# A change to a kernel

A Trainium2 kernel in raw Bass. Each change is traced through the code before it is run; then its result is given, and at the end why.

## The kernel

This version passes the check below. Parts that the changes do not touch are left out, as marked.

~~~python
import concourse.bass as bass
from concourse import mybir
from contextlib import ExitStack
H = 2
BLK = 64
NB = 7
CH = NB * BLK
TAIL = (NB - 1) * BLK
MOVES = 2 * H
C = 64
# ... lines 11 to 16 stand in the diff
ITERS = 5
EPS_W = 1e-5
EPS_LN = 1e-5
SLOT2 = [0, 1, 0, 1, 0, 1, 2]
SLOT3 = [0, 1, 2, 0, 1, 2, 3]
NX = 4
ROUTE_GEXP = 3
OUTSIDE = 16384.0
def hybrid_kernel(nc, x, g0, b0, g1, b1v, rw, w1, b1, w2, b2, k_eye, k_fold, k_group, k_block, k_band,
                  k_rank, k_sel, out):
    f32, bf16, f32r = mybir.dt.float32, mybir.dt.bfloat16, mybir.dt.float32r
    ALU, ACT, AX = mybir.AluOpType, mybir.ActivationFunctionType, mybir.AxisListType
    IMGS, HH, WW, _ = x.shape
    NP = IMGS // H
    TOK = HH * WW
    CPI = TOK // CH
    G = NP * CPI
    N = IMGS * TOK
    PTOK = H * TOK // 128
# ... lines 36 to 45 left out
    with ctx:
        def sb(name, shape, dt=f32):
            return ctx.enter_context(nc.sbuf_tensor(name, shape, dt))
        def pb(name, shape):
            return ctx.enter_context(nc.psum_tensor(name, shape, f32))
# ... lines 51 to 57 stand in the diff
        selector = sb("selector", [128, H * 4 * 128], bf16)
        outside = sb("outside", [KEYS, 4 * H * BLK], bf16)
# ... lines 60 to 66 stand in the diff
        w1_lo = sb("w1_lo", [128, E * C], f32r)
# ... lines 68 to 74 stand in the diff
        logits = sb("logits", [128, NB * CPI, E])
        def carve(at, shape, dt=f32, rows=128, base=arena, size=ARENA):
            n = 1
            for d in shape:
                n *= d
            cols = n if dt != bf16 else (n + 1) // 2
            assert at[0] + cols <= size, (at, n)
            view = base[0:rows, at[0]:at[0] + cols]
            at[0] += cols
            if dt != f32:
                view = view.bitcast(dt)
            if len(shape) == 2:
                view = view.rearrange("p (a b) -> p a b", a=shape[0])
            if len(shape) == 3:
                view = view.rearrange("p (a b c) -> p a b c", a=shape[0], b=shape[1])
            return view
        x1 = carve([0], [NX, PTOK * C], base=resid, size=G * CH)
        at = [4 * CH]
        colsum = carve(at, [NP, C])
        colsum2 = carve(at, [2, C])
        gram = carve(at, [C])
        srow = carve(at, [C])
        scol = carve(at, [1])
        outer = carve(at, [C])
        psig = carve(at, [2, C])
        pq = carve(at, [2, C])
        p15 = carve(at, [C])
        covd = carve(at, [C])
        small1 = carve(at, [16])
# ... lines 104 to 111 stand in the diff
        block = carve(at, [64])
        gam0 = carve(at, [C], rows=64)
        at = [0]
        x2 = carve(at, [4, CH])
        keys_t = carve(at, [7, CH + 2 * WIN])
        qry = carve(at, [3, NB, H * BLK])
        at = [ARENA - 3 * NB * CPI * E]
        pick = carve(at, [3, NB * CPI * E]).rearrange("p k (t e) -> p k t e", e=E)
        at3 = [0]
        tn_in = carve(at3, [2, H * CH], rows=64)
        hid = carve(at3, [2, H * CH])
        gated = carve(at3, [2, H * CH])
# ... lines 124 to 145 stand in the diff
        p2 = pb("p2", [128, 512])
        p34 = pb("p34", [128, 2, 512])
        p56 = pb("p56", [128, 2, 512])
        p7 = pb("p7", [128, 512])
        s_const, s_weights, s_x1 = sem("consts_in"), sem("weights_in"), [sem(f"x1_in{i}") for i in range(NX)]
        s_x1p = {n: [sem(f"x1_piece_in{n}_{i}") for i in range(3)] for n in (0, NP - 1)}
        s_zero, s_prep, s_prep_pool = sem("zeroed"), sem("prep_done"), sem("prep_pool")
        s_gram, s_colsum = sem("gram_done"), sem("colsum_done")
        s_cd, s_cp, s_ca = sem("chain_dve"), sem("chain_pe"), sem("chain_act")
        s_x2 = [sem(f"x2_in{i}") for i in range(7)]
        s_xt, s_xts, s_y, s_ys, s_yb = sem("xt"), sem("xt_copied"), sem("y"), sem("y_copied"), sem("yb")
        s_v, s_w, s_ln, s_r, s_n = sem("norm_steps"), sem("norm_var"), sem("norm_log"), sem("norm_rsqrt"), sem("norm_newton")
# ... lines 158 to 165 stand in the diff
        s_ti = [sem(f"tn_in{i}") for i in range(2)]
        s_hi, s_lo, s_cs, s_cpt = sem("tn_hi"), sem("tn_lo"), sem("comb_steps"), sem("comb_parts")
        s_ct, s_cts, s_ctd = sem("comb_t"), sem("comb_t_copied"), sem("comb_t_doubled")
        s_h, s_g, s_c, s_gm = sem("hidden"), sem("gelu"), sem("weights_spread"), sem("gated")
        s_l2, s_y3s, s_tt, s_fin = sem("second_layer"), sem("expert_sum_copied"), sem("back_t"), sem("fin")
        s_out = [sem(f"stored{i}") for i in range(2)]
        def wait(eng, s, n):
            if not isinstance(n, int) or n > 0:
                eng.wait_ge(s, n)
        def walk(eng, step, period, chunks, skew, after=lambda c: None):
# ... lines 176 to 189 left out
        def prv(c, d):
            return (c - d) % CPI
        def norms(has):
            lo = 0 if has(0) else 1 if has(3) else 2
            hi = 3 if has(4) else 2 if has(3) else 1
            return lo, hi
        def route_image(g, c):
            im = g // 7 - (1 if c == 6 else 2)
            return im if 0 <= im < NP - 1 and c != 5 else None
        blk = ctx.enter_context(nc.Block())
        @blk.sync
        def _(sp):
            def load(n):
                pieces = PIECES if n in s_x1p else [(0, PTOK * C)]
                for k, (lo, hi) in enumerate(pieces):
                    sp.dma_start(x1[:, n % NX, lo:hi], x_pairs[n][:, lo:hi])\
                      .then_inc(s_x1[n % NX] if k == len(pieces) - 1 else s_x1p[n][k], 16)
            for n in range(NX):
# ... lines 208 to 219 stand in the diff
                load(n)
            def step(g, c, has):
                if has(0):
                    wait(sp, s_xt, g - 2)
                    for tile, tokens in pieces(x_tokens, g, x2[:, SLOT3[c], :]):
                        sp.dma_start(tile, tokens).then_inc(s_x2[c], 16)
            walk(sp, step, 7, G, 0)
            sp.wait_ge(s_xt, G)
            def step3(g, c, has):
                if has(0):
                    wait(sp, s_hi, g - 1)
                    wait(sp, s_lo, g - 1)
                    sp.dma_start(tn_in[:, c, :].rearrange("p (h n) -> p h n", h=H),
                                 spill[g].rearrange("(h p) n -> p h n", h=H)).then_inc(s_ti[c], 16)
                if has(2):
                    wait(sp, s_fin, g - 1)
                    for tile, tokens in pieces(out_tokens, g - 2, fin[:, c, :]):
                        sp.dma_start(tokens, tile).then_inc(s_out[c], 16)
            for c in range(2):
                sp.wait_ge(s_sp[c], 16)
                step3(c, c, lambda d: d == 0)
            for k in range(3):
                spilled = sum(1 for c in range(7) if SLOT2[c] == k) * NP
                sp.wait_ge(s_sp[k], 16 * spilled)
            sp.wait_ge(s_s, G)
# ... lines 245 to 249 left out
            for c in range(2):
                sp.wait_ge(s_out[c], 16 * MOVES * (G // 2))
        @blk.gpsimd
        def _(pool):
            v = nc.gpsimd
            for dst, src in ((w1_f[0:64, :].rearrange("d (e f) -> d e f", e=E), w1.rearrange("e d f -> d e f")),
                             (w1_f[64:128, :].rearrange("d (e f) -> d e f", e=E), w1.rearrange("e d f -> d e f")),
                             (w2_s[:, :, :], w2.rearrange("(j e) f d -> (e f) j d", e=2)),
                             (b1_s[:, :], b1.rearrange("(j e) f -> (e f) j", e=2))):
# ... lines 259 to 264 stand in the diff
            v.memset(white[:, :, :], 0.0)
            v.memset(ones, 1.0)
            v.memset(v_s[:, :, :, :], 1.0).then_inc(s_zero, 1)
            pool.wait_ge(s_zero, 1)
            for h in range(H):
                pool.dma_start(router[64 * h:64 * h + 64, h, :], rw.rearrange("e c -> c e"),
# ... lines 271 to 291 stand in the diff
                v.tensor_copy(b2_p[r:r + 64, k, :], bias_p[r:r + 64, p, 0:H * C]).then_inc(s_prep_pool, 1)
                n += 1
                pool.wait_ge(s_prep_pool, n)
# ... lines 295 to 301 stand in the diff
            v.memset(qry, 0.0)
            v.memset(keys_t[:, 0, 0:WIN], 0.0)
            v.memset(keys_t[:, 6, WIN + CH:], 0.0).then_inc(s_zero, 1)
            def step(g, c, has):
# ... lines 306 to 312 stand in the diff
                    sl = SLOT2[cq]
                    wait(pool, s_t, q + 1)
# ... lines 315 to 321 stand in the diff
                    wait(pool, s_tn, q + 1)
                    v.tensor_tensor(resid[:, bass.ds(q * CH, CH)], t_s[:, sl].rearrange("p b c -> p (b c)"),
                                    tn_s[:, sl].rearrange("p b c -> p (b c)"), ALU.add).then_inc(s_res, 1)
            def after(c):
                if c == 2:
                    pool.wait_ge(s_s, G)
                    v.memset(ct_s, 0.0)
                    v.memset(cparts, 0.0).then_inc(s_zero, 1)
            walk(pool, step, 7, G, 5, after)
        @blk.scalar
# ... lines 332 to 338 stand in the diff
            act.wait_ge(s_ca, 2)
            a.activation(small1[0:64, 4:5], small1[0:64, 3:4], ACT.Exp, scale=-0.5).then_inc(s_ca, 1)
            act.wait_ge(s_cd, 4)
            def step(g, c, has):
                if has(0):
                    wait(act, s_xt, g + 1)
                    wait(act, s_y, g)
                    a.activation(xt_s[:, :], p01[:, 0, 0:CH], ACT.Identity, bias=neg_mean[:, :]).then_inc(s_xts, 1)
                if has(6):
                    q, cq = g - 6, prv(c, 6)
                    wait(act, s_l, q + 1)
                    if cq == 0:
                        before = q // 7 - 1 if isinstance(q, int) else cur["period"] - 1
                        if not isinstance(before, int) or before >= 0:
                            wait(act, s_top, before * 17 + 1)
                    a.activation(logits[:, cq * NB:(cq + 1) * NB, :], p2[:, CH:CH + NB * E].rearrange("p (b e) -> p b e", b=NB),
# ... lines 355 to 362 stand in the diff
                    wait(act, s_s, q - 1)
                    if isinstance(q, int) and q == 0:
                        act.wait_ge(s_zero, 2)
                    if cq < 6:
                        a.activation(keys_t[:, cq + 1, 0:WIN], p2[:, CH - WIN:CH], ACT.Copy)
                    if cq > 0:
                        a.activation(keys_t[:, cq - 1, WIN + CH:], p2[:, 0:WIN], ACT.Copy)
                    a.activation(keys_t[:, cq, WIN:WIN + CH], p2[:, 0:CH], ACT.Copy).then_inc(s_kts, 1)
                    for h in range(H):
                        r = slice(64 * h, 64 * h + 64)
                        last = a.activation(qry[r, SLOT2[cq], :, 64 * h:64 * h + 64], p2[r, 0:CH].rearrange("p (b q) -> p b q", b=NB), ACT.Copy)
                    last.then_inc(s_xnts, 1)
                if has(3):
# ... lines 376 to 382 stand in the diff
                    wait(act, s_vt, q + 1)
                    wait(act, s_o, q)
                    a.activation(v_s[:, :, :, 0:C].rearrange("p b h c -> p (b h) c"),
                                 p56[0:KEYS].rearrange("p a (n c) -> p (a n) c", c=C)[:, 0:NB * H, :], ACT.Copy).then_inc(s_vs, 1)
                if has(5):
                    q, sl = g - 5, SLOT2[prv(c, 5)]
                    wait(act, s_tnt, q + 1)
                    wait(act, s_l, q - 1)
                    if not isinstance(q, int) or q >= 2:
                        uses = sum(1 for k in range(prv(c, 5)) if SLOT2[k] == sl)
                        per = sum(1 for k in range(7) if SLOT2[k] == sl)
                        image = q // 7 if isinstance(q, int) else cur["i"](prv(c, 5))
                        wait(act, s_sp[sl], 16 * (image * per + uses))
                    a.activation(tnt_s[:, sl, :], p01[:, 0, 0:CH], ACT.Copy).then_inc(s_tnts, 1)
                    wait(act, s_tnts, q + 1)
                    act.dma_start(spill[q], tnt_s[:, sl, :]).then_inc(s_sp[sl], 16)
                im = image_routed(g, c)
                if c == ROUTE_GEXP and im is not None:
                    wait(act, s_gap, im + 1)
                    a.activation(top[:, 3, :], top[:, 2, :], ACT.Exp).then_inc(s_gexp, 1)
                lo, hi = norms(has)
                if lo < hi:
                    wait(act, s_w, g + 1)
                    a.activation(sm[:, 6, lo:hi, :], sm[:, 4, lo:hi, :], ACT.Ln, scale=1.0 / C).then_inc(s_ln, 1)
                    wait(act, s_ln, g + 1)
                    a.activation(sm[:, 7, lo:hi, :], sm[:, 6, lo:hi, :], ACT.Exp, scale=-0.5).then_inc(s_r, 1)
# ... lines 409 to 429 left out
            def double(g, c):
                wait(act, s_cts, g + 1)
                wait(act, s_l2, 4 * (g - 1))
                a.activation(ct_s[H * CP:, c, :], ct_s[0:H * CP, c, :], ACT.Copy).then_inc(s_ctd, 1)
            def high(g, c, n):
                wait(act, s_ti[c], 16 * n)
                wait(act, s_h, 4 * (g - 1))
                a.activation(thl[0:64, c], tn_in[:, c].rearrange("p (h n) -> p h n", h=H), ACT.Copy).then_inc(s_hi, 1)
            def step3(g, c, has, i, first=0):
# ... lines 439 to 441 left out
                if has(1):
                    wait(act, s_l2, 4 * g)
                    wait(act, s_tt, g - 1)
                    a.activation(y3, p2[:, 0:CH], ACT.Copy).then_inc(s_y3s, 1)
# ... lines 446 to 452 left out
            for c in range(7):
                step(G + c, c, lambda d, c=c: d > c)
                if c == 3:
                    act.wait_ge(s_t2, G)
                    high(0, 0, 1)
                    a.preload_act_table_set("gelu_and_others")
                if c == 4:
                    act.wait_ge(s_zero, 3)
# ... lines 461 to 476 left out
        def _(dve):
            v = nc.vector
            n_cd = [0]
            def link(ins):
                n_cd[0] += 1
                ins.then_inc(s_cd, 1)
                dve.wait_ge(s_cd, n_cd[0])
            for n in range(NP):
                if n in s_x1p:
                    for k in range(3):
                        dve.wait_ge(s_x1p[n][k], 16)
                dve.wait_ge(s_x1[n % NX], 16 * (n // NX + 1))
                v.tensor_reduce(colsum[:, n, :], x1[:, n % NX, :].rearrange("p (t c) -> p c t", c=C), AX.X, ALU.add).then_inc(s_colsum, 1)
            dve.wait_ge(s_colsum, NP)
# ... lines 491 to 496 stand in the diff
            v.tensor_copy(gram[0:64], p34[0:64, 0, 0:C])
            link(v.tensor_copy(gram[64:128], p34[64:128, 0, C:2 * C]))
            dve.wait_ge(s_cp, 1)
            v.tensor_copy(scol, p2[:, C:C + 1])
            link(v.tensor_copy(srow, p2[:, 0:C]))
            v.tensor_scalar(neg_mean[:, :], scol, -1.0 / N, None, ALU.mult)
            link(v.tensor_scalar(outer, srow, scol, -1.0 / N, ALU.mult, ALU.mult))
            link(v.tensor_tensor(outer, outer, p2[:, 2 * C:3 * C], ALU.add))
            link(v.tensor_tensor(outer, outer, block, ALU.mult))
# ... lines 506 to 514 left out
            for it in range(ITERS - 1):
                dve.wait_ge(s_cp, 3 + 2 * it)
                v.tensor_scalar(p15[0:64], psig[0:64, 0, :], 1.5, None, ALU.mult)
                link(v.tensor_copy(pq[0:64].rearrange("p a b -> p (a b)"), p2[0:64, 0:2 * C]))
                dve.wait_ge(s_cp, 4 + 2 * it)
                link(v.scalar_tensor_tensor(psig[0:64, 0, :], p7[0:64, 0:C], -0.5, p15[0:64], ALU.mult, ALU.add))
            dve.wait_ge(s_ca, 3)
            link(v.tensor_tensor(small1[0:64, 5:6], small1[0:64, 0:1], small1[0:64, 4:5], ALU.mult))
            link(v.scalar_tensor_tensor(small1[0:64, 6:7], small1[0:64, 5:6], -0.5, small1[0:64, 4:5], ALU.mult, ALU.mult))
            link(v.scalar_tensor_tensor(small1[0:64, 7:8], small1[0:64, 6:7], 1.5, small1[0:64, 4:5], ALU.add, ALU.mult))
            link(v.tensor_scalar(rmat[0:64], psig[0:64, 0, :], small1[0:64, 7:8], None, ALU.mult))
# ... lines 526 to 534 stand in the diff
                    wait(dve, s_gexp, im + 1)
                else:
                    wait(dve, s_top, im * 17 + (k + 1 if k < 12 else k))
                val = pick[:, 2]
                r = 0 if k < 6 else 1
                def over_e(x):
                    return x.unsqueeze(2).to_broadcast([128, T, E])
                if k in (0, 6):
                    ins = v.tensor_reduce(top[:, r, :], val, AX.X, ALU.max)
                if k in (1, 7):
                    ins = v.tensor_tensor(pick[:, r], val, over_e(top[:, r, :]), ALU.is_equal)
                if k in (2, 8):
                    ins = v.tensor_tensor(pick[:, r], pick[:, r], rank[:, :].unsqueeze(1).to_broadcast([128, T, E]), ALU.mult)
                if k in (3, 9):
                    ins = v.tensor_reduce(top[:, 4, :], pick[:, r], AX.X, ALU.max)
                if k in (4, 10):
                    ins = v.tensor_tensor(pick[:, r], pick[:, r], over_e(top[:, 4, :]), ALU.is_equal)
                if k == 5:
                    ins = v.scalar_tensor_tensor(val, pick[:, 0], -1e30, val, ALU.mult, ALU.add)
                if k == 11:
                    v.tensor_tensor(top[:, 2, :], top[:, 1, :], top[:, 0, :], ALU.subtract).then_inc(s_gap, 1)
                    return
                if k == 12:
                    ins = v.tensor_scalar(top[:, 0, :], top[:, 3, :], 1.0, None, ALU.add)
                if k == 13:
                    ins = v.reciprocal(top[:, 1, :], top[:, 0, :])
                if k == 14:
                    ins = v.tensor_tensor(top[:, 2, :], top[:, 3, :], top[:, 1, :], ALU.mult)
                if k == 15:
                    ins = v.tensor_tensor(pick[:, 0], pick[:, 0], over_e(top[:, 1, :]), ALU.mult)
# ... lines 565 to 605 stand in the diff
                routed = None if im is None or c == 5 else 3 * ((c + 1) % 7)
                if routed is not None:
                    route(im, routed)
                    route(im, routed + 1)
                if has(6) and prv(c, 6) == 6:
                    wait(dve, s_ls, g - 5)
                    v.tensor_copy(pick[:, 2], logits[:, :, :]).then_inc(s_top, 1)
                if lo < hi:
                    wait(dve, s_r, g + 1)
                    v.tensor_tensor(sm[:, 8, lo:hi, :], sm[:, 4, lo:hi, :], sm[:, 7, lo:hi, :], ALU.mult).then_inc(s_n, 1)
                    wait(dve, s_n, g * 3 + 1)
                    v.scalar_tensor_tensor(sm[:, 8, lo:hi, :], sm[:, 8, lo:hi, :], -0.5 / C, sm[:, 7, lo:hi, :], ALU.mult, ALU.mult).then_inc(s_n, 1)
                    wait(dve, s_n, g * 3 + 2)
                    v.scalar_tensor_tensor(sm[:, 9, lo:hi, :], sm[:, 8, lo:hi, :], 1.5, sm[:, 7, lo:hi, :], ALU.add, ALU.mult).then_inc(s_n, 1)
# ... lines 620 to 628 stand in the diff
                    for b in range(NB):
                        last = v.scalar_tensor_tensor(t_s[:, sl3, b, :], o_s[:, b, 0:C], sm[:, 9, 1, b:b + 1], gam1[:, :],
                                                      ALU.mult, ALU.mult)
                    last.then_inc(s_t, 1)
                if routed is not None:
                    route(im, routed + 2)
# ... lines 635 to 643 stand in the diff
                step(g, g % 7, lambda d, g=g: d <= g)
            with dve.Fori(2, G // 7) as i:
                cur["period"] = i
                for c in range(7):
                    step(i * 7 + c, c, lambda d: True)
            def ct_copy(g, c):
                wait(dve, s_ct, g + 1)
                v.tensor_copy(ct_s[0:H * CP, c, :], p7[0:H * CP, 0:CH]).then_inc(s_cts, 1)
            def low(g, c):
                wait(dve, s_hi, g + 1)
# ... lines 654 to 661 stand in the diff
                else:
                    wait(dve, s_cs, g * 4 + k)
                if k == 1:
                    v.tensor_tensor(cr, src, parts[:, 0], ALU.subtract).then_inc(s_cs, 1)
                if k == 2:
                    v.tensor_copy(parts[:, 1], cr).then_inc(s_cs, 1)
                if k == 3:
                    v.tensor_tensor(cf, cr, parts[:, 1], ALU.subtract).then_inc(s_cs, 1)
                if k == 4:
                    v.tensor_copy(parts[:, 2], cf).then_inc(s_cpt, 1)
            def gate(g, c, j):
# ... lines 673 to 676 left out
                v.tensor_tensor(gated[:, j % 2, :].rearrange("p (h n) -> p h n", h=H),
                                hid[:, j % 2, :].rearrange("p (h n) -> p h n", h=H),
                                p01[:, :, 0:CH], ALU.mult).then_inc(s_gm, 1)
# ... lines 680 to 698 left out
            def finish(q, cq):
                wait(dve, s_tt, q + 1)
                stored(dve, q, cq)
                v.tensor_tensor(fin[:, cq, :], p7[:, 0:CH], resid[:, bass.ds(q * CH, CH)], ALU.add).then_inc(s_fin, 1)
            def stored(eng, q, cq):
                if isinstance(q, int):
                    wait(eng, s_out[cq], 16 * MOVES * (q // 2))
                else:
                    wait(eng, s_out[cq], 16 * MOVES * cur["fin"])
            for c in range(7):
# ... lines 709 to 711 left out
                if c == 3:
                    dve.wait_ge(s_zero, 3)
# ... lines 714 to 732 left out
        def _(pe):
            t = nc.tensor
            def flip(dst, src, weights, width=BLK, blocks=range(NB)):
                for b in blocks:
                    for h in range(H):
                        last = t.matmul(dst[64 * h:64 * h + 64, b * width:(b + 1) * width], src[:, b * BLK:(b + 1) * BLK],
# ... lines 739 to 744 left out
            def from_paired(dst, src, weights, width, bias=None):
                alone = bias is None
                if not alone:
                    t.matmul(dst[:, 0:NB * width], ones_h[:, :], bias[:, :], start=True, stop=False)
                for b in range(NB // 2):
                    t.matmul(dst[:, b * 2 * width:(b + 1) * 2 * width], src[:, b * 128:(b + 1) * 128], weights,
                             start=alone, stop=alone)
                for h in range(H):
                    last = t.matmul(dst[64 * h:64 * h + 64, (NB - 1) * width:NB * width], src[:, (NB - 1) * BLK:CH],
# ... lines 754 to 759 stand in the diff
                        lo, hi = k * 2 * C - (n - 2 * m) * PTOK * C, (k + 1) * 2 * C - (n - 2 * m) * PTOK * C
                        for p in range(3):
                            if n in s_x1p and lo <= PIECES[p][0] < hi:
                                pe.wait_ge(s_x1p[n][p], 16)
                        if lo <= (PIECES[3][0] if n in s_x1p else 0) < hi:
                            pe.wait_ge(s_x1[n % NX], 16 * (n // NX + 1))
                    tile = two[:, k * 2 * C:(k + 1) * 2 * C]
                    last = t.matmul(p34[:, 0, 0:2 * C], tile, tile, start=(m == 0 and k == 0),
# ... lines 768 to 774 stand in the diff
            t.matmul(p2[:, C:C + 1], colsum2.rearrange("p a b -> p (a b)"), ones[:, 0:1], start=True, stop=True)
            t.matmul(p2[:, 2 * C:3 * C], fold, gram, start=True, stop=True).then_inc(s_cp, 1)
            pe.wait_ge(s_x2[0], 16 * MOVES)
            to_paired(p01[:, 0], x2[:, 0, :]).then_inc(s_xt, 1)
            pe.wait_ge(s_cd, 9)
            t.matmul(p7[0:64, 0:1], group, small1[0:64, 1:2], start=True, stop=True).then_inc(s_cp, 1)
            for it in range(ITERS - 1):
                pe.wait_ge(s_cd, 14 + 2 * it)
                t.matmul(p2[0:64, 0:2 * C], psig[0:64, 0, :], psig[0:64].rearrange("p a b -> p (a b)"),
                         start=True, stop=True).then_inc(s_cp, 1)
                pe.wait_ge(s_cd, 15 + 2 * it)
                t.matmul(p7[0:64, 0:C], pq[0:64, 0, :], pq[0:64, 1, :], start=True, stop=True).then_inc(s_cp, 1)
            pe.wait_ge(s_cd, 14 + 2 * (ITERS - 1) + 5)
            t.matmul(p2[:, 0:C], fold[0:64, :], rmat[0:64], start=True, stop=True).then_inc(s_cp, 1)
            def step(g, c, has):
                if has(0) and not (isinstance(g, int) and g == 0):
                    pe.wait_ge(s_x2[c], 16 * MOVES * ((g // 7 if isinstance(g, int) else cur["i"]) + 1))
                    wait(pe, s_tnts, g - 5)
                    to_paired(p01[:, 0], x2[:, SLOT3[c], :]).then_inc(s_xt, 1)
                if has(6):
                    q, sl = g - 6, SLOT2[prv(c, 6)]
# ... lines 796 to 808 stand in the diff
                    wait(pe, s_xn, q + 1)
                    wait(pe, s_xnts, q)
                    wait(pe, s_ls, g - 5)
                    to_paired(p2, xn_s[:, :, :].rearrange("p b c -> p (b c)")).then_inc(s_xnt, 1)
                if has(3):
# ... lines 814 to 816 left out
                    wait(pe, s_t, q)
                    for cell in range(NB):
                        for half in range(2):
                            b, h = (cell // 2 * 2 + half, cell % 2) if cell < NB - 1 else (cell, half)
                            last = t.matmul(p7[64 * half:64 * half + 64, cell * (C + 1):(cell + 1) * (C + 1)],
                                            prob[:, b, 64 * h:64 * h + 64], v_s[:, b, h, :], start=True, stop=True)
                    last.then_inc(s_o, 1)
                if has(2):
                    q, cq = g - 2, prv(c, 2)
                    wait(pe, s_kts, q + 2 if has(1) else q + 1)
                    wait(pe, s_vs, q)
                    for b in range(NB):
                        last = t.transpose(p56[0:KEYS, b // 4, (b % 4) * 128:(b % 4 + 1) * 128],
                                           keys_t[:, cq, b * BLK:b * BLK + KEYS], eye[:, :])
                    last.then_inc(s_vt, 1)
                if has(5):
                    q, sl = g - 5, SLOT2[prv(c, 5)]
                    wait(pe, s_tn, q + 1)
# ... lines 835 to 838 left out
                    to_paired(p01[:, 0], tn_s[:, sl].rearrange("p b c -> p (b c)")).then_inc(s_tnt, 1)
                if has(2):
                    q, cq = g - 2, prv(c, 2)
                    wait(pe, s_xnts, q + 2 if has(1) else q + 1)
                    wait(pe, s_p, q)
                    for k, blocks in enumerate((range(4), range(4, NB))):
                        t.matmul(p34[0:KEYS, k, 0:128 * len(blocks)], eye_h[0:KEYS, 0:KEYS], outside[:, 0:128 * len(blocks)],
                                 start=True, stop=False)
                        for b in blocks:
                            last = t.matmul(p34[0:KEYS, k, (b % 4) * 128:(b % 4 + 1) * 128],
                                            keys_t[:, cq, b * BLK:b * BLK + KEYS], qry[:, SLOT2[cq], b, :],
                                            start=False, stop=b == blocks[-1])
                    last.then_inc(s_s, 1)
# ... lines 852 to 858 left out
            def comb_t(g, c):
# ... lines 860 to 864 left out
                for h in range(H):
                    last = t.matmul(p7[CP * h:CP * h + CP, (NB - 1) * BLK:CH], cparts[:, c, (NB - 1) * CP:NB * CP],
                                    eye_h[:, 64 * h:64 * h + 64], start=True, stop=True)
                last.then_inc(s_ct, 1)
            def first_layer(g, c, j):
# ... lines 870 to 874 left out
                for k, w in enumerate((w1_hi, w1_lo)):
                    for h in range(H):
                        last = t.matmul(bank[:, h, 0:CH], w[:, 128 * j:128 * (j + 1)], thl[:, c, h, :],
                                        start=(k == 0), stop=(k == 1))
                last.then_inc(s_h, 1)
            def spread(g, c, j):
# ... lines 881 to 884 left out
                for h in range(H):
                    last = t.matmul(p01[:, h, 0:CH], selector[:, (4 * h + j) * 128:(4 * h + j + 1) * 128],
                                    ct_s[:, c, :], start=True, stop=True)
                last.then_inc(s_c, 1)
            def second_layer(g, c, j):
# ... lines 890 to 897 left out
                for h in range(H):
                    last = t.matmul(p2[64 * h:64 * h + 64, 0:CH], w2_s[:, j, :], gated[:, j % 2, h * CH:(h + 1) * CH],
                                    start=False, stop=(j == 3))
                last.then_inc(s_l2, 1)
            def back(g, more):
# ... lines 903 to 905 left out
                to_paired(p7, y3).then_inc(s_tt, 1)
# ... lines 907 to 922 left out
            for c in range(7):
                step(G + c, c, lambda d, c=c: d > c)
                if c == 4:
                    pe.wait_ge(s_t, G)
# ... lines 927 to 932 left out
            pe.wait_ge(s_ys, G)
# ... lines 934 to 978 left out
~~~

## The check

Each version is built for the chip and then run in the instruction-level simulator with its race detector on. The run must end, and the outputs must be finite and agree with the reference within bounds. A version can fail by a data race, a semaphore race, a deadlock, NaN or inf, wrong values, a read of memory that it has not written, or a refusal by the build. The simulator fills memory that was never written with NaN and refuses most reads of bytes that still belong to an earlier tile. The race detector takes semaphore waits and drains, with what follows from them, as order. Queue order serves between TensorE's matmuls and transposes, except in the row-tile case below; on another engine it does not order a compute instruction's write after an earlier compute instruction's read, whatever the distance. It also counts as data races, when nothing orders them, two engines on one PSUM bank and 32-partition quadrant, reads included; two matmuls from different row tiles of one tiling mode into one bank and quadrant; and two Pool instructions in which different Q7 cores both read or both write the same 16 partitions, the cores being counted from each operand's start partition. A wait on an engine's compute instruction covers its earlier compute instructions. Most reads of SBUF or PSUM bytes last written under another tensor's name are refused, padding included.

## Change 1, to the kernel above

~~~diff
--- before.py
+++ after.py
@@ -11,6 +11,7 @@
 WIN = 16
 KEYS = BLK + 2 * WIN
 E = 8
+EM = E + 1
 PARTS = 3
 CP = 32
 M_GROUP = 16
@@ -51,7 +52,7 @@
         def sem(name):
             return ctx.enter_context(nc.semaphore(name))
         resid = sb("resid", [128, G * CH])
-        comb = sb("comb", [128, G * NB * E])
+        comb = sb("comb", [128, G * NB * EM])
         eye = sb("eye", [128, 128])
         band = sb("band", [KEYS, BLK])
         rank = sb("rank", [128, E])
@@ -60,7 +61,7 @@
         eye_h = sb("eye_h", [128, 128], bf16)
         gam1 = sb("gam1", [128, C])
         bet1 = sb("bet1", [128, C])
-        white = sb("white", [128, H, C])
+        white = sb("white", [128, H, C + 1])
         router = sb("router", [128, H, E])
         neg_mean = sb("neg_mean", [128, 1])
         w1_hi = sb("w1_hi", [128, E * C], f32r)
@@ -68,7 +69,7 @@
         w2_s = sb("w2_s", [128, 4, C])
         b1_s = sb("b1_s", [128, 4])
         b2_p = sb("b2_p", [128, 2, H * C], bf16)
-        bet0_rows = sb("bet0_rows", [128, CH], bf16)
+        bet0_rows = sb("bet0_rows", [128, NB * (C + 1)], bf16)
         ones_h = sb("ones_h", [128, 128], bf16)
         ARENA = 9016
         arena = sb("arena", [128, ARENA])
@@ -104,8 +105,9 @@
         rmat = carve(at, [C])
         sel_f = carve(at, [H * 4 * 128])
         w1_f = carve(at, [E * C])
-        bias_f = carve(at, [(H + 1) * C])
-        bias_p = carve(at, [PARTS, (H + 1) * C], bf16)
+        bias_f = carve(at, [H * C + C + 1])
+        bias_p = carve(at, [PARTS, H * C + C + 2], bf16)
+        wmean = carve(at, [4])
         fold = carve(at, [128])
         ones = carve(at, [128])
         group = carve(at, [64], rows=64)
@@ -124,22 +126,22 @@
         y3 = carve(at3, [CH])
         fin = carve(at3, [2, CH])
         ct_s = carve(at3, [2, CH], bf16)
-        cf = carve(at3, [NB, E])
-        cr = carve(at3, [NB, E])
+        cf = carve(at3, [NB, EM])
+        cr = carve(at3, [NB, EM])
         cparts = carve(at3, [2, NB * CP], bf16)
-        with nc.sbuf_tensor("yb", [128, CPI, CH], f32) as yb:
+        with nc.sbuf_tensor("yb", [128, CPI, NB, C + 1], f32) as yb:
             pass
         thl = sb("thl", [128, 2, H, CH], f32r)
-        sb("yb_tail", [128, (CPI - 2 * H) * CH])
+        sb("yb_tail", [128, (CPI - 2 * H) * CH + CPI * NB])
         xt_s = sb("xt_s", [128, CH])
         xn_s = sb("xn_s", [128, NB, C])
         v_s = sb("v_s", [KEYS, NB, H, C + 1])
         prob = sb("prob", [KEYS, NB, H * BLK])
-        sq = sb("sq", [128, NB, C + 1])
+        sq = sb("sq", [128, 2, NB, C + 1])
         t_s = sb("t_s", [128, 3, NB, C])
         tn_s = sb("tn_s", [128, 3, NB, C])
         tnt_s = sb("tnt_s", [128, 3, CH])
-        st = sb("st", [128, 2, NB, 6])
+        st = sb("st", [128, NB, 6])
         sm = sb("sm", [128, 10, 3, NB])
         top = sb("top", [128, 5, NB * CPI])
         p01 = pb("p01", [128, 2, 512])
@@ -158,8 +160,9 @@
         s_red, s_xn = sem("pv_squares_summed"), sem("xn")
         s_xnt, s_kts, s_xnts = sem("xn_t"), sem("keys_copied"), sem("keys_and_queries_copied")
         s_vt, s_vs, s_s, s_p, s_o = sem("v"), sem("v_copied"), sem("scores"), sem("probs"), sem("pv")
-        s_sq, s_t = sem("pv_squared"), sem("t_scaled")
-        s_t2, s_tn = sem("t2"), sem("tn")
+        s_sqy, s_sq, s_t = sem("y_squared"), sem("pv_squared"), sem("t_scaled")
+        s_ws, s_wc, s_bc = sem("weight_sums"), sem("weights_centered"), sem("bias_centered")
+        s_t2, s_tn, s_mr = sem("t2"), sem("tn"), sem("mean_scaled")
         s_res, s_tnt, s_tnts, s_l, s_ls = sem("resid"), sem("tn_t"), sem("tn_t_copied"), sem("logits"), sem("logits_copied")
         s_sp = [sem(f"spilled{i}") for i in range(3)]
         s_top, s_gap, s_gexp, s_comb = sem("top_steps"), sem("top_gap"), sem("top_exp"), sem("combined")
@@ -208,12 +211,17 @@
                 load(n)
             for dst, src in ((eye[:, :], k_eye), (fold, k_fold), (group, k_group),
                              (block, k_block), (band[:, :], k_band),
-                             (rank[:, :], k_rank.partition_broadcast(128)), (sel_f[:, :], k_sel),
+                             (rank[:, :], k_rank.partition_broadcast(128)),
                              (gam0, g0.rearrange("a b c d -> (a b c d)").partition_broadcast(64)),
-                             (bias_f[:, H * C:], b0.rearrange("a b c d -> (a b c d)").partition_broadcast(128)),
+                             (bias_f[:, H * C:H * C + C], b0.rearrange("a b c d -> (a b c d)").partition_broadcast(128)),
                              (gam1[:, :], g1.partition_broadcast(128)),
                              (bet1[:, :], b1v.partition_broadcast(128))):
                 sp.dma_start(dst, src).then_inc(s_const, 16)
+            sp.wait_ge(s_zero, 1)
+            for h in range(H):
+                for p in range(PARTS):
+                    r = CP * h + E * p
+                    sp.dma_start(sel_f[r + p:r + p + E, :], k_sel[r:r + E, :]).then_inc(s_const, 16)
             for n in range(NX, NP):
                 sp.wait_ge(s_gram, n + 1 - NX)
                 sp.wait_ge(s_colsum, n + 1 - NX)
@@ -259,6 +267,7 @@
                 pool.dma_start(dst, src, allow_slow_non_contiguous=True).then_inc(s_weights, 16)
             v.memset(router[:, :, :], 0.0)
             v.memset(bias_f[:, 0:H * C], 0.0)
+            v.memset(sel_f, 0.0)
             v.memset(bet0_rows[:, :], 0.0)
             v.memset(b2_p[:, :, :], 0.0)
             v.memset(ones_h[:, :], 1.0)
@@ -271,21 +280,23 @@
                                allow_slow_non_contiguous=True).then_inc(s_weights, 16)
                 for d in range(2):
                     for p in range(PARTS):
-                        r = H * CP * d + CP * h + E * p
+                        r = H * CP * d + CP * h + EM * p
                         pool.dma_start(bias_f[r:r + E, C * h:C * h + C], b2).then_inc(s_weights, 16)
-            pool.wait_ge(s_weights, 16 * (4 + H * (1 + 2 * PARTS)))
-            pool.wait_ge(s_const, 16 * 11)
+                        pool.dma_start(bias_f[r + E:r + EM, C * h:C * h + C], k_sel[0:1, 0:C]).then_inc(s_weights, 16)
+            pool.wait_ge(s_weights, 16 * (4 + H * (1 + 4 * PARTS)))
+            pool.wait_ge(s_const, 16 * 16)
+            pool.wait_ge(s_bc, 3)
             n = 0
             v.tensor_copy(selector[:, :], sel_f)
             v.tensor_copy(eye_h[:, :], eye[:, :])
             v.tensor_scalar(outside[:, :].rearrange("p (n q) -> p n q", q=BLK),
                             band[:, :].unsqueeze(1).to_broadcast([KEYS, 4 * H, BLK]), -1.0, OUTSIDE, ALU.add, ALU.mult)
             for p in range(PARTS):
-                v.tensor_copy(bias_p[:, p, :], bias_f).then_inc(s_prep_pool, 1)
+                v.tensor_copy(bias_p[:, p, 0:H * C + C + 1], bias_f).then_inc(s_prep_pool, 1)
                 n += 1
                 pool.wait_ge(s_prep_pool, n)
                 if p < PARTS - 1:
-                    v.tensor_tensor(bias_f, bias_f, bias_p[:, p, :], ALU.subtract).then_inc(s_prep_pool, 1)
+                    v.tensor_tensor(bias_f, bias_f, bias_p[:, p, 0:H * C + C + 1], ALU.subtract).then_inc(s_prep_pool, 1)
                     n += 1
                     pool.wait_ge(s_prep_pool, n)
             for p, (r, k) in enumerate(((0, 0), (64, 0), (0, 1))):
@@ -295,7 +306,7 @@
             for p in range(PARTS):
                 r = slice(32 * p, 32 * p + 1)
                 v.tensor_copy(bet0_rows[r, :].rearrange("p (b c) -> p b c", b=NB),
-                              bias_p[r, p, H * C:].unsqueeze(1).to_broadcast([1, NB, C])).then_inc(s_prep_pool, 1)
+                              bias_p[r, p, H * C:H * C + C + 1].unsqueeze(1).to_broadcast([1, NB, C + 1])).then_inc(s_prep_pool, 1)
                 n += 1
                 pool.wait_ge(s_prep_pool, n)
             pool.wait_ge(s_prep, 1)
@@ -306,7 +317,7 @@
                 if has(1):
                     q, cq = g - 1, prv(c, 1)
                     wait(pool, s_xn, g + 1 if has(0) else G)
-                    ybc = yb[:, cq].rearrange("p (b c) -> p b c", b=NB)
+                    ybc = yb[:, cq, :, 0:C]
                     v.tensor_tensor(ybc, ybc, bet1[:, :].unsqueeze(1).to_broadcast([128, NB, C]), ALU.add).then_inc(s_yb, 1)
                 if has(3):
                     q, cq = g - 3, prv(c, 3)
@@ -315,7 +326,7 @@
                     wait(pool, s_yb, q + 1)
                     if has(4):
                         wait(pool, s_tn, q)
-                    v.tensor_tensor(t_s[:, sl], t_s[:, sl], yb[:, cq].rearrange("p (b c) -> p b c", b=NB),
+                    v.tensor_tensor(t_s[:, sl], t_s[:, sl], yb[:, cq, :, 0:C],
                                     ALU.add).then_inc(s_t2, 1)
                 if has(4):
                     q, sl = g - 4, SLOT2[prv(c, 4)]
@@ -332,7 +343,7 @@
         def _(act):
             a = nc.scalar
             a.preload_act_table_set("natural_log_exp_and_others")
-            act.wait_ge(s_weights, 16 * (4 + H * (1 + 2 * PARTS)))
+            act.wait_ge(s_wc, 1)
             a.activation(w1_hi[:, :], w1_f, ACT.Copy).then_inc(s_ca, 1)
             act.wait_ge(s_cd, 10)
             a.activation(small1[0:64, 3:4], small1[0:64, 0:1], ACT.Ln).then_inc(s_ca, 1)
@@ -355,8 +366,12 @@
                                  ACT.Copy).then_inc(s_ls, 1)
                 if has(0):
                     wait(act, s_y, g + 1)
+                    wait(act, s_w, g)
+                    y_s = p01[:, 1, 0:NB * (C + 1)].rearrange("p (b c) -> p b c", b=NB)
+                    a.activation(sq[:, 0], y_s, ACT.Square).then_inc(s_sqy, 1)
                     wait(act, s_t2, g - 6)
-                    a.activation(yb[:, c, :], p01[:, 1, 0:CH], ACT.Copy).then_inc(s_ys, 1)
+                    wait(act, s_tn, g - 6)
+                    a.activation(yb[:, c], y_s, ACT.Copy).then_inc(s_ys, 1)
                 if has(1):
                     q, cq = g - 1, prv(c, 1)
                     wait(act, s_xnt, q + 1)
@@ -376,7 +391,7 @@
                     q = g - 3
                     wait(act, s_o, q + 1)
                     wait(act, s_w, g)
-                    a.activation(sq[:, :, :], p7[:, 0:NB * (C + 1)].rearrange("p (b c) -> p b c", b=NB),
+                    a.activation(sq[:, 1], p7[:, 0:NB * (C + 1)].rearrange("p (b c) -> p b c", b=NB),
                                  ACT.Square).then_inc(s_sq, 1)
                 if has(2):
                     q = g - 2
@@ -491,6 +506,19 @@
             for k in range(2):
                 last = v.tensor_reduce(colsum2[:, k, :], colsum.rearrange("p n c -> p c n"), AX.X, ALU.add)
             link(last)
+            dve.wait_ge(s_const, 16 * 10)
+            v.tensor_reduce(wmean[:, 2:3], bias_f[:, H * C:H * C + C], AX.X, ALU.add).then_inc(s_bc, 1)
+            dve.wait_ge(s_bc, 1)
+            v.tensor_scalar(bias_f[:, H * C + C:], wmean[:, 2:3], 1.0 / C, None, ALU.mult).then_inc(s_bc, 1)
+            dve.wait_ge(s_bc, 2)
+            v.tensor_scalar(bias_f[:, H * C:H * C + C], bias_f[:, H * C:H * C + C], bias_f[:, H * C + C:], None,
+                            ALU.subtract).then_inc(s_bc, 1)
+            dve.wait_ge(s_ws, 1)
+            v.scalar_tensor_tensor(w1_f, p01[:, 0, 0:E * C], -0.5 / C, w1_f, ALU.mult, ALU.add).then_inc(s_wc, 1)
+            for h in range(H):
+                r = slice(64 * h, 64 * h + 64)
+                v.scalar_tensor_tensor(router[r, h, :], p01[r, 1, h * E:(h + 1) * E], -1.0 / C, router[r, h, :],
+                                       ALU.mult, ALU.add).then_inc(s_wc, 1)
             dve.wait_ge(s_ca, 1)
             v.tensor_tensor(w1_lo[:, :], w1_f, w1_hi[:, :].bitcast(f32), ALU.subtract)
             dve.wait_ge(s_gram, NP)
@@ -526,9 +554,14 @@
             link(v.tensor_tensor(rmat[0:64], rmat[0:64], gam0, ALU.mult))
             dve.wait_ge(s_cp, 3 + 2 * (ITERS - 1))
             dve.wait_ge(s_zero, 1)
-            v.tensor_copy(white[0:64, 0, :], p2[0:64, 0:C])
+            link(v.tensor_reduce(wmean[:, 0:1], p2[:, 0:C], AX.X, ALU.add))
+            link(v.tensor_scalar(wmean[:, 1:2], wmean[:, 0:1], 1.0 / C, None, ALU.mult))
             dve.wait_ge(s_prep_pool, 4 * PARTS - 1)
-            v.tensor_copy(white[64:128, 1, :], p2[64:128, 0:C]).then_inc(s_prep, 1)
+            for h in range(H):
+                r = slice(64 * h, 64 * h + 64)
+                v.tensor_copy(white[r, h, C:], wmean[r, 1:2])
+                last = v.tensor_scalar(white[r, h, 0:C], p2[r, 0:C], wmean[r, 1:2], None, ALU.subtract)
+            last.then_inc(s_prep, 1)
             T = NB * CPI
             def route(im, k):
                 if k == 12:
@@ -565,41 +598,39 @@
                 if k == 16:
                     ins = v.tensor_tensor(pick[:, 1], pick[:, 1], over_e(top[:, 2, :]), ALU.mult)
                 if k == 17:
-                    v.tensor_tensor(comb[:, bass.ds(im * (T * E), T * E)].rearrange("p (t e) -> p t e", e=E),
+                    v.tensor_tensor(comb[:, bass.ds(im * (T * EM), T * EM)].rearrange("p (t e) -> p t e", e=EM)[:, :, 0:E],
                                     pick[:, 0], pick[:, 1], ALU.add).then_inc(s_comb, 1)
                     return
                 ins.then_inc(s_top, 1)
             def step(g, c, has):
                 lo, hi = norms(has)
-                ybc = yb[:, c].rearrange("p (b c) -> p b c", b=NB)
                 sl3, sl4 = SLOT2[prv(c, 3)], SLOT2[prv(c, 4)]
                 o_s = p7[:, 0:NB * (C + 1)].rearrange("p (b c) -> p b c", b=NB)
-                ab = slice(0 if has(0) else 1, 2 if has(4) else 1)
-                two = slice(0 if has(0) else 2, 3 if has(4) else 1, 2)
                 if has(0):
-                    wait(dve, s_ys, g + 1)
-                    for b in range(NB):
-                        last = v.bn_stats(st[:, 0, b, :], ybc[:, b, :])
+                    wait(dve, s_sqy, g + 1)
+                if has(3):
+                    wait(dve, s_sq, g - 2)
+                if has(0) or has(3):
+                    of = slice(0 if has(0) else 1, 2 if has(3) else 1)
+                    v.tensor_reduce(sm[:, 0, of, :], sq[:, of, :, 0:C], AX.X, ALU.add).then_inc(s_red, 1)
+                    wait(dve, s_red, g + 1)
+                if has(0):
+                    last = v.tensor_scalar(sm[:, 4, 0, :], sm[:, 0, 0, :], C * EPS_LN, None, ALU.add)
+                if has(3):
+                    last = v.scalar_tensor_tensor(sm[:, 4, 1, :], sq[:, 1, :, C], C * EPS_LN, sm[:, 0, 1, :], ALU.mult, ALU.add)
                 if has(4):
                     wait(dve, s_t2, g - 3)
                     for b in range(NB):
-                        last = v.bn_stats(st[:, 1, b, :], t_s[:, sl4, b, :])
-                if lo < hi:
+                        last = v.bn_stats(st[:, b, :], t_s[:, sl4, b, :])
                     last.then_inc(s_v, 1)
-                    wait(dve, s_v, g * 3 + 1)
-                    v.tensor_tensor(sm[:, 0, two, :], st[:, ab, :, 1], st[:, ab, :, 4], ALU.add)
-                    v.tensor_tensor(sm[:, 1, two, :], st[:, ab, :, 1], st[:, ab, :, 4], ALU.subtract)
-                    v.scalar_tensor_tensor(sm[:, 2, two, :], st[:, ab, :, 2], C * EPS_LN, st[:, ab, :, 5], ALU.add, ALU.add).then_inc(s_v, 1)
-                    wait(dve, s_v, g * 3 + 2)
-                    v.tensor_scalar(sm[:, 3, two, :], sm[:, 0, two, :], 0.5, None, ALU.mult)
-                    v.tensor_tensor(sm[:, 4, two, :], sm[:, 1, two, :], sm[:, 1, two, :], ALU.mult).then_inc(s_v, 1)
-                    wait(dve, s_v, g * 3 + 3)
-                    last = v.scalar_tensor_tensor(sm[:, 4, two, :], sm[:, 4, two, :], C / 4.0, sm[:, 2, two, :], ALU.mult, ALU.add)
-                if has(3):
-                    wait(dve, s_sq, g - 2)
-                    v.tensor_reduce(sm[:, 0, 1, :], sq[:, :, 0:C], AX.X, ALU.add).then_inc(s_red, 1)
-                    wait(dve, s_red, g - 2)
-                    last = v.scalar_tensor_tensor(sm[:, 4, 1, :], sq[:, :, C], C * EPS_LN, sm[:, 0, 1, :], ALU.mult, ALU.add)
+                    wait(dve, s_v, (g - 4) * 3 + 1)
+                    v.tensor_tensor(sm[:, 0, 2, :], st[:, :, 1], st[:, :, 4], ALU.add)
+                    v.tensor_tensor(sm[:, 1, 2, :], st[:, :, 1], st[:, :, 4], ALU.subtract)
+                    v.scalar_tensor_tensor(sm[:, 2, 2, :], st[:, :, 2], C * EPS_LN, st[:, :, 5], ALU.add, ALU.add).then_inc(s_v, 1)
+                    wait(dve, s_v, (g - 4) * 3 + 2)
+                    v.tensor_tensor(sm[:, 4, 2, :], sm[:, 1, 2, :], sm[:, 1, 2, :], ALU.mult).then_inc(s_v, 1)
+                    wait(dve, s_v, (g - 4) * 3 + 3)
+                    last = v.scalar_tensor_tensor(sm[:, 4, 2, :], sm[:, 4, 2, :], C / 4.0, sm[:, 2, 2, :], ALU.mult, ALU.add)
                 if lo < hi:
                     last.then_inc(s_w, 1)
                 im = route_image(g, c) if isinstance(g, int) else cur["period"] - (1 if c == 6 else 2)
@@ -620,9 +651,9 @@
                     wait(dve, s_n, g * 3 + 3)
                 if has(0):
                     wait(dve, s_xnt, g)
-                    for b in range(NB):
-                        last = v.tensor_scalar(xn_s[:, b, :], ybc[:, b, :], sm[:, 3, 0, b:b + 1], sm[:, 9, 0, b:b + 1],
-                                               ALU.subtract, ALU.mult)
+                    wait(dve, s_ys, g + 1)
+                    last = v.tensor_tensor(xn_s[:, :, :], yb[:, c, :, 0:C],
+                                           sm[:, 9, 0, :].unsqueeze(2).to_broadcast([128, NB, C]), ALU.mult)
                     last.then_inc(s_xn, 1)
                 if has(3):
                     wait(dve, s_res, g - 4)
@@ -635,9 +666,11 @@
                 if has(4):
                     wait(dve, s_res, g - 5)
                     wait(dve, s_tnt, g - 5)
-                    for b in range(NB):
-                        last = v.tensor_scalar(tn_s[:, sl4, b, :], t_s[:, sl4, b, :], sm[:, 3, 2, b:b + 1], sm[:, 9, 2, b:b + 1],
-                                               ALU.subtract, ALU.mult)
+                    v.scalar_tensor_tensor(sm[:, 3, 2, :], sm[:, 0, 2, :], -0.5, sm[:, 9, 2, :], ALU.mult, ALU.mult).then_inc(s_mr, 1)
+                    v.tensor_tensor(tn_s[:, sl4], t_s[:, sl4], sm[:, 9, 2, :].unsqueeze(2).to_broadcast([128, NB, C]), ALU.mult)
+                    wait(dve, s_mr, g - 3)
+                    last = v.tensor_tensor(comb[:, bass.ds((g - 4) * (NB * EM), NB * EM)].rearrange("p (b e) -> p b e", e=EM)[:, :, E],
+                                           yb[:, prv(c, 4), :, C], sm[:, 3, 2, :], ALU.add)
                     last.then_inc(s_tn, 1)
             cur = {}
             for g in range(14):
@@ -654,8 +687,8 @@
                 v.tensor_tensor(thl[64:128, c], tn_in[:, c].rearrange("p (h n) -> p h n", h=H),
                                 thl[0:64, c].bitcast(f32), ALU.subtract).then_inc(s_lo, 1)
             def parts_step(g, c, k):
-                src = comb[:, bass.ds(g * (NB * E), NB * E)].rearrange("p (b e) -> p b e", b=NB)
-                parts = cparts[:, c].rearrange("p (b k e) -> p k b e", b=NB, k=CP // E)
+                src = comb[:, bass.ds(g * (NB * EM), NB * EM)].rearrange("p (b e) -> p b e", b=NB)
+                parts = cparts[:, c].rearrange("p (b n) -> p b n", b=NB)[:, :, 0:PARTS * EM].rearrange("p b (k e) -> p k b e", k=PARTS)
                 if k == 0:
                     wait(dve, s_ct, g - 1)
                     v.tensor_scalar(parts[:, 0], src, 1.0, None, ALU.mult).then_inc(s_cs, 1)
@@ -754,6 +787,12 @@
                                     weights[:, h * width:(h + 1) * width], start=alone, stop=True)
                 return last
             for m in range(NP // 2):
+                if m == 2:
+                    pe.wait_ge(s_weights, 16 * (4 + H * (1 + 4 * PARTS)))
+                    pe.wait_ge(s_zero, 1)
+                    t.matmul(p01[:, 0, 0:E * C], ones, w1_f, start=True, stop=True)
+                    t.matmul(p01[:, 1, 0:H * E], ones, router[:, :, :].rearrange("p h e -> p (h e)"),
+                             start=True, stop=True).then_inc(s_ws, 1)
                 two = x1[:, 2 * m % NX:2 * m % NX + 2, :].rearrange("p a f -> p (a f)")
                 for k in range(PTOK):
                     for n in range(2 * m, 2 * m + 2):
@@ -768,7 +807,7 @@
                                     stop=(m == NP // 2 - 1 and k == PTOK - 1))
                     if k in (PTOK // 2, PTOK - 1):
                         last.then_inc(s_gram, 1)
-            pe.wait_ge(s_const, 16 * 11)
+            pe.wait_ge(s_const, 16 * 16)
             pe.wait_ge(s_zero, 1)
             pe.wait_ge(s_cd, 2)
             t.matmul(p2[:, 0:C], ones, colsum2[:, 0, :], start=True, stop=True)
@@ -796,13 +835,15 @@
                     wait(pe, s_tnts, q + 1)
                     wait(pe, s_xnts, min(g - 1, G) if isinstance(g, int) else g - 1)
                     wait(pe, s_ls, q)
+                    if not isinstance(q, int) or q == 0:
+                        wait(pe, s_wc, 1 + H)
                     from_paired(p2[:, CH:], tnt_s[:, sl, :], router[:, :, :].rearrange("p h e -> p (h e)"), E).then_inc(s_l, 1)
                 if has(0):
                     if isinstance(g, int) and g == 0:
                         pe.wait_ge(s_prep, 1)
                     wait(pe, s_ys, g)
                     wait(pe, s_xts, g + 1)
-                    from_paired(p01[:, 1], xt_s[:, :], white[:, :, :].rearrange("p h c -> p (h c)"), C,
+                    from_paired(p01[:, 1], xt_s[:, :], white[:, :, :].rearrange("p h c -> p (h c)"), C + 1,
                                 bias=bet0_rows).then_inc(s_y, 1)
                 if has(1):
                     q = g - 1
~~~

### Trace

Step 1. Hunks in diff order.
- `EM = E + 1` is new; comb grows to 9 columns per block.
- white and bet0_rows widen to C+1.
- bias_f becomes 193 columns, bias_p 3x194 bf16, and wmean is new, all in the arena.
- cf, cr, yb, yb_tail and sq grow; st shrinks.
- New semaphores: s_sqy, s_ws, s_wc, s_bc, s_mr.
- SP: sel_f leaves the constant list and arrives as six DMAs on s_const after s_zero.
- Pool: sel_f memset, rows from k_sel into bias_f, new counts, a wait on s_bc, yb views.
- ACT: w1_hi waits on s_wc; a Square of p01 bank 1 goes into sq[:, 0]; yb waits on s_tn.
- DVE: centers bias, w1, router and white; new norm steps, xn, tn and comb column E.
- PE: two sum matmuls into p01 at m == 2; counts; the y matmul at width 65.

Step 2. Space. The shapes are consistent with NP = 8 and CPI = 7, though the input sizes are not printed. Bytes per partition: resid 100352, comb 14112, constants and weights to ones_h 12042, arena 36064, logits 1568, yb 12740, xt_s and xn_s 3584, v_s 3640, prob 3584, sq 3640, t_s/tn_s/tnt_s 16128, st/sm/top 1988. The total is 209442, against about 212992 usable. It fits with about 3.5 KB left. thl (1792) plus yb_tail (1344 + 49) equals yb (3185 words), so the alias still matches. In the arena, cparts ends at 7518, below pick's start at 7840.

Step 3. DMA counts. s_weights: 4 + 2·(1 + 12) = 30, and `16 * (4 + H * (1 + 4 * PARTS))` is 30 DMAs. s_const: 10 in the list plus 6 for sel_f is 16, which the Pool and PE waits ask for. s_prep_pool: 5 + 3 + 3 = 11 = 4·PARTS − 1. Those totals close.

Step 4. Does `dve.wait_ge(s_const, 16 * 10)` mean that the ten listed loads have landed? It guards `v.tensor_reduce(wmean[:, 2:3], bias_f[:, H * C:H * C + C]...)`, whose bytes come from the eighth listed DMA. SP issues all ten on s_const, then executes `sp.wait_ge(s_zero, 1)`, then issues six more DMAs on the same s_const. s_zero is raised by a Pool memset, and Pool waits for no s_const before it. So the six sel_f DMAs may be in flight while any of the ten is unfinished. With nine of ten landed and one sel_f landed, s_const is 160.

Step 5. Does anything else order them? The Trainium skill's DMA page says that completion is not FIFO per issuing engine, and that two DMAs in flight on one semaphore can fill each other's count. DVE arrives there after the colsum reductions, which wait on s_x1 and s_x1p only. Nothing holds the sel_f DMAs until DVE has passed. The later PE and Pool waits take the full 256 and are not ambiguous; this one takes 160 out of 256. By count alone, different increments can meet it.

Step 6. Can the new startup waits deadlock? Loads 4..7 need s_gram up to 4, which m = 0 and m = 1 supply with two increments each. PE at m == 2 needs s_weights and s_zero, both from Pool before Pool's wait on s_bc. DVE then gets s_ws, raises s_wc, ACT writes w1_hi and raises s_ca. No cycle, given NP of at least 6.

Step 7. The p01 sums. The w1 sum is 512 columns, one bank; the router sum goes to bank 1. w1_f is held twice over partitions, so −0.5/C is right; router has one nonzero half per h, so −1/C is right. PE next writes p01[:, 0] after `pe.wait_ge(s_cd, 2)`, which covers the DVE reads before that link. Bank 1 follows s_prep, later still on DVE. Logits wait for s_wc of 3.

Step 8. Constants by value. sel_f rows land at 32h + 9p, and the ninth row stays zero from the memset. The bias row for column E takes `k_sel[0:1, 0:C]`; its contents are not printed, but ones are what expert 0's selector would hold. 27 of 32 columns of cparts are used and the rest are zeroed.

Step 9. sq and p01 bank 1. The Square waits for `s_y, g + 1` and `s_w, g`; the DVE reduction of step g−1 precedes that s_w. PE rewrites bank 1 only after `s_ys, g`, raised by the ACT copy after the Square. Width 65·7 = 455 fits the bank.

Step 10. Norm counts. s_red rises once in every step with has(0) or has(3), so at g = 0, at a middle step and at G+2 the wait g+1 is met. s_v rises three times per chunk g−4: waits (g−4)·3+1, +2, +3 agree, at g = 4 being 1, 2, 3. s_mr reaches g−3 at chunk g−4. DVE writing sm[:, 0] in slots 0 and 1 after its earlier reads is covered by `s_r`, which follows s_w through ACT; slot 2, read again for s_mr, is covered by the wait on s_mr.

Step 11. yb lifetime. DVE now reads yb column C at has(4). The overwrite of slot c waits for `s_tn, g - 6`, which includes chunk g−7. In the tail, thl covers chunks 0 to 3 of yb; ACT at c == 3 has passed `s_w` of G+4, later than DVE's reads of those chunks at steps up to G. That closes.

Step 12. Values. Centered y leaves its mean in yb column C; t·rstd lacks −mean·rstd, and −0.5 times the sum of the two half means gives it. Both enter comb's ninth column and come back through the ones row. The algebra holds.

Step 13. Weighing. The only possible fault found is the partial wait of 160 on s_const, with six more DMAs on the same semaphore. If different increments can meet it at that point, it stands on every schedule as an ambiguous wait, even where timing happens to deliver the right data. A detector may name it through bias_f as a data race, but the wait is met first. The forecast is a semaphore race.

Verdict before the run: it fails with a semaphore race (chance of passing: 15 in 100).

### Result

The version passed the check. It also gave the right result on a Trainium2 chip.

## Why change 1 passed

A near version failed with a data race:

~~~text
RaceCondition: Single-core race (core 0)
READ(bet0_rows) without proper synchronization with prior op WRITE(bet0_rows) which is Pool instruction #56, but this READ is only synchronized with Pool instructions through #17.
Prior Instruction I-451 :  PL TensorCopy wait:S[prep_pool]>=8 out=[dt.bfloat16@bet0_rows_set:[[455, 1], [1, 455]]] in=[dt.bfloat16@arena_set+9764:[[18032, 1], [0, 7], [1, 65]]]  update:S[prep_pool]++1
[cut]
~~~

From that version to this one:

~~~diff
--- before.py
+++ after.py
@@ -557,9 +557,9 @@
             link(v.tensor_reduce(wmean[:, 0:1], p2[:, 0:C], AX.X, ALU.add))
             link(v.tensor_scalar(wmean[:, 1:2], wmean[:, 0:1], 1.0 / C, None, ALU.mult))
+            dve.wait_ge(s_prep_pool, 4 * PARTS - 1)
             for h in range(H):
                 r = slice(64 * h, 64 * h + 64)
                 v.tensor_copy(white[r, h, C:], wmean[r, 1:2])
                 last = v.tensor_scalar(white[r, h, 0:C], p2[r, 0:C], wmean[r, 1:2], None, ALU.subtract)
-            dve.wait_ge(s_prep_pool, 4 * PARTS - 1)
             last.then_inc(s_prep, 1)
             T = NB * CPI
~~~

The near version shows one place where this change can break: the handoff of `bet0_rows` from Pool to PE. Pool writes it in the last three preparation copies. PE reads it as `bias=bet0_rows`, and of the printed waits before that read only `pe.wait_ge(s_prep, 1)` can put it behind those copies, so DVE must not raise `s_prep` until Pool is done. `dve.wait_ge(s_prep_pool, 4 * PARTS - 1)` asks for 11 = 5 + 3 + 3 increments, and it stands before the loop whose last `tensor_scalar` carries the `s_prep` increment.

The near version put that wait after the loop. By the code, `last.then_inc(s_prep, 1)` attaches to an instruction already issued, so the wait no longer held the increment back. The message agrees: PE's read is synchronized with Pool only through #17, while the write is #56. That write waits for `prep_pool` at 8, which makes it the first of the three `bet0_rows` copies; its source at +9764 matches `bias_p[r, 0, H * C:...]`. PE's earlier `s_zero` wait is likely what gives #17. The old kernel had the same wait before the copy carrying the increment.

The partial `s_const` wait did not fail. No run shows why.

The trace in hindsight. Step 13 and the verdict went wrong as a forecast. The count in steps 4 and 5 is right: `dve.wait_ge(s_const, 16 * 10)` takes 160 of 256, and six `sel_f` DMAs share the semaphore behind only `s_zero`. The DMA page does say that DMAs in flight on one semaphore can fill each other's count. Step 13 turned this into a fault "on every schedule" without showing that the checker counts it as one. The run did not flag it. One correct chip run would not remove a hazard.

No step visited where the `s_prep_pool` wait stands. Step 3 closed its total of 11, and step 9 took up PE's bank without asking who orders `bet0_rows`. The printed `s_prep_pool` wait before the loop, whose last `tensor_scalar` carries the `s_prep` increment, would have closed that risk.

To carry over. When a change rewrites the instruction that carries a handoff increment, check that the wait it relies on is issued before that instruction, not merely before the `then_inc` line. Until it is shown that nothing else orders the DMAs, report a partial wait on a shared DMA semaphore as a possible hazard, not as a certain failure.
